# A change to a kernel

A Trainium2 kernel in raw Bass. Each change is traced through the code before it is run; then its result is given, and at the end why.

## The inputs

From the reference program:

~~~python
kernel_name = 'mk_flamingo_gated_d2_seqx_r8_51db41'
~~~

The reference program's inputs, by name, type and shape:

~~~text
x: float32 [4, 256, 256]
ctx_1024: float32 [4, 256, 128]
g_xattn: float32 [2]
g_ffn: float32 [2]
L0_xattn_in_proj_w: float32 [256, 128]
L0_xattn_conv_w: float32 [256, 4]
L0_xattn_conv_b: float32 [256]
L0_xattn_x_proj_w: float32 [40, 256]
L0_xattn_dt_proj_w: float32 [256, 8]
L0_xattn_dt_proj_b: float32 [256]
L0_xattn_A_log: float32 [256, 16]
L0_xattn_D: float32 [256]
L0_ffn_sw1: float32 [2, 256, 176]
L0_ffn_sb1: float32 [2, 176]
L0_ffn_sw2: float32 [2, 176, 256]
L0_ffn_sb2: float32 [2, 256]
L0_ffn_rw1: float32 [32, 256, 176]
L0_ffn_rb1: float32 [32, 176]
L0_ffn_rw2: float32 [32, 176, 256]
L0_ffn_rb2: float32 [32, 256]
L0_ffn_router_w: float32 [256, 32]
L0_ffn_router_b: float32 [32]
L1_xattn_Wq: float32 [128, 128]
L1_xattn_bq: float32 [128]
L1_xattn_Wk: float32 [128, 128]
L1_xattn_bk: float32 [128]
L1_ffn_Wr: float32 [16, 256]
L1_ffn_bias: float32 [16]
L1_ffn_Wg: float32 [16, 256, 128]
L1_ffn_Wu: float32 [16, 256, 128]
L1_ffn_Wd: float32 [16, 128, 256]
L1_ffn_sWg: float32 [256, 128]
L1_ffn_sWu: float32 [256, 128]
L1_ffn_sWd: float32 [128, 256]
~~~

## The kernel

This version passes the check below. Parts that the changes do not touch are left out, as marked.

~~~python
from contextlib import ExitStack
import concourse.bass as bass
from concourse import mybir
from concourse.alu_op_type import AluOpType as ALU
F32 = mybir.dt.float32
BF16 = mybir.dt.bfloat16
F16 = mybir.dt.float16
I32 = mybir.dt.int32
U32 = mybir.dt.uint32
ACT = mybir.ActivationFunctionType
AX = mybir.AxisListType
P = 128
# ... lines 13 to 23 left out
        self.w1_in = new("w1_in")
# ... lines 25 to 73 left out
class LayerSemaphores:
    def __init__(self, new, i):
        self.xn_out = new(f"xn_out_l{i}")
        self.logits_psum = new(f"logits_psum_l{i}")
        self.shifted = new(f"shifted_l{i}")
        self.exped = new(f"exped_l{i}")
        self.chosen_made = new(f"chosen_made_l{i}")
        self.rank_psum = new(f"rank_psum_l{i}")
        self.hot_made = new(f"hot_made_l{i}")
        self.map_used = new(f"map_used_l{i}")
        self.tok_made = new(f"tok_made_l{i}")
        self.sh_psum = new(f"sh_psum_l{i}")
        self.sh_made = new(f"sh_made_l{i}")
        self.base_psum = new(f"base_psum_l{i}")
        self.based = new(f"based_l{i}")
class RouteSemaphores:
    def __init__(self, new):
        self.owner_made = new("owner_made")
        self.owner_psum = new("owner_psum")
        self.owner_ready = new("owner_ready")
# ... lines 94 to 96 left out
        self.last_psum = new("last_psum")
        self.last_made = new("last_made")
class LoopSemaphores:
    def __init__(self, new):
        self.xgT_psum = new("xgT_psum")
        self.xgT_made = new("xgT_made")
# ... lines 103 to 110 stand in the diff
        self.gathered0 = new("gathered0")
        self.gathered1 = new("gathered1")
        self.gathered2 = new("gathered2")
        self.gathered3 = new("gathered3")
        self.y_out0 = new("y_out0")
        self.y_out1 = new("y_out1")
# ... lines 117 to 119 left out
        self.y_out = [self.y_out0, self.y_out1, self.y_out2, self.y_out3]
# ... lines 121 to 124 left out
class AttentionSemaphores:
    def __init__(self, new):
# ... lines 127 to 143 left out
        self.wgu_in = new("wgu_in")
# ... lines 145 to 157 left out
class Layer:
    def __init__(self, i, done, slot_done, fetch_done, direct, spare, E, K, tiles, s, rows, y_rows, logits, cut, above, chosen, key,
                 row_i, tile_i, slot_i, tile_h, slot_f):
        self.i = i
        self.done = done
        self.slot_done = slot_done
        self.fetch_done = fetch_done
        self.direct = direct
        self.spare = spare
        self.E = E
        self.K = K
        self.tiles = tiles
# ... lines 170 to 173 left out
        self.cut = cut
# ... lines 175 to 182 left out
def flamingo_two_layer_kernel(nc, io, out):
    B, L, DM = io["x"].shape
# ... lines 185 to 189 left out
    E0, _, H0 = io["L0_ffn_rw1"].shape
    NSH = io["L0_ffn_sw1"].shape[0]
    E1, _, H1 = io["L1_ffn_Wg"].shape
    K0, K1 = 6, 2
    T = B * L
    NT = T // P
    HH = H0 // 2
    TILES0 = (T * K0 + E0 * (P - 1)) // P
    TILES1 = (T * K1 + E1 * (P - 1)) // P
    CH = 2 * L
    NB = DS * 2
# ... lines 201 to 212 stand in the diff
        def semaphore(name):
            return stack.enter_context(nc.semaphore(name))
        bank = stack.enter_context(nc.psum_tensor("bank", [P, 8, 512], F32))
        xn_rows0 = nc.dram_tensor("xn_rows0", [P + T, DM + E0], F32, kind="Internal").ap()
        xn_rows1 = nc.dram_tensor("xn_rows1", [P + T, DM + E1], F32, kind="Internal").ap()
        y_rows0 = nc.dram_tensor("y_rows0", [TILES0 * P, DM], F32, kind="Internal").ap()
        y_rows1 = nc.dram_tensor("y_rows1", [TILES1 * P, DM], F32, kind="Internal").ap()
        ident = sb("ident", [P, P])
        eye3 = sb("eye3", [P, NB], BF16)
        before = sb("before", [P, P], BF16)
# ... lines 223 to 234 left out
        xs = sb("xs", [P, NT, DM])
# ... lines 236 to 250 left out
        wr_rows = sb("wr_rows", [E1, DM])
        rbias1 = sb("rbias1", [P, E1])
        sw1 = sb("sw1", [P, NSH * 2, H0])
        b1_rows = sb("b1_rows", [E0, H0])
        b1T = sb("b1T", [HH, 2, E0])
        sb1 = sb("sb1", [HH, NSH, 2])
# ... lines 257 to 261 left out
        w1 = sb("w1", [P, E0, 2, H0], on=r1)
# ... lines 263 to 286 left out
        wgu = sb("wgu", [P, E1 * 2, 2, H1], on=r2)
        wd = sb("wd", [P, E1, DM], on=r2)
        r2.close()
        hold2 = sb("hold2", [P, E0 * 2 * DM])
        r3 = ExitStack()
# ... lines 292 to 294 left out
        sz = sb("sz", [P, NT, DM], on=r3)
# ... lines 296 to 325 left out
        inflow = sb("inflow", [P, 2, 2, CH], on=r3b)
        state = sb("state", [P, 2, CH], on=r3b)
        prod = sb("prod", [P, 2, 2, CH], on=r3b)
        r3b.close()
        r3.close()
        r3 = ExitStack()
# ... lines 332 to 344 stand in the diff
        wsum = sb("wsum", [P, NT], on=r3)
        wall = sb("wall", [P, NT], on=r3)
        wrec = sb("wrec", [P, NT], on=r3)
        wcol = sb("wcol", [P, 4], on=r3)
        chosen = sb("chosen", [P, NT, E0], BF16, on=r3)
        ntiles = sb("ntiles", [P, E0], on=r3)
# ... lines 351 to 369 left out
        xg_late = sb("xg_late", [P, LATE, DM + E0], on=r3h)
# ... lines 371 to 373 left out
        cut = sb("cut", [P, NT, E0 + 8 - K0], on=r3h)
        r3h.close()
        r3h = ExitStack()
        xg_mid = sb("xg_mid", [P, MID, DM + E0], on=r3h)
# ... lines 378 to 385 left out
        kT = sb("kT", [P, T], on=r3e)
        r3e.close()
        r3e = ExitStack()
        tile_hot = sb("tile_hot", [P, NT, K0, TILES0], F16, on=r3e)
        r3e.close()
# ... lines 391 to 397 stand in the diff
        r3.close()
        def flat(t, n, start=0):
            ap = t[:]
            if len(ap.shape) > 2:
                names = " ".join("abcde"[:len(ap.shape) - 1])
                ap = ap.rearrange(f"p {names} -> p ({names})")
            return ap[:, start:start + n]
        def cols(p):
            return slice(p * CH, (p + 1) * CH)
        s = MambaSemaphores(semaphore)
        lp = LoopSemaphores(semaphore)
        route = RouteSemaphores(semaphore)
        norm = NormSemaphores(semaphore)
        layers = []
        for i, (E, K, tiles, H) in enumerate(((E0, K0, TILES0, H0), (E1, K1, TILES1, H1))):
# ... lines 413 to 419 stand in the diff
                above=flat(above, NT * E).rearrange("p (j e) -> p j e", e=E),
                chosen=flat(chosen, NT * E), key=flat(key, NT * E).rearrange("p (j e) -> p j e", e=E),
                row_i=flat(row_i, NT * K).rearrange("p (j k) -> p j k", k=K),
                tile_i=flat(tile_i, NT * K), slot_i=flat(slot_i, NT * K),
                tile_h=flat(tile_h, NT * K).rearrange("p (j k) -> p j k", k=K),
                slot_f=flat(slot_f, NT * K).rearrange("p (j k) -> p j k", k=K),
            ))
        a = AttentionSemaphores(semaphore)
# ... lines 428 to 443 stand in the diff
            return 16 * (ly.slot_done[t % R] + t // R + n)
        norm_order = [("moe0", j) for j in range(NT)]
        COMBINE_STEPS = NT + 2
        def combine_norms(j):
            return ([("attention", j - 1)] if 1 <= j <= NT else []) + ([("moe1", j - 2)] if j >= 2 else [])
# ... lines 449 to 453 left out
        by_dve = [[(j, k) for j in range(NT) for k in range(ly.K) if (j, k) not in by_act[ly.i]] for ly in layers]
        MAP_LAG = 2
        map_order = []
        for ly in layers:
# ... lines 458 to 476 left out
        LOGIT_BANKS = ((5, 3), (0, 0))
        RANK_AT = ((7, 0), (6, 0))
        COUNT_AT = ((7, NT * E0), (7, 0))
        BASE_BANK = ((5, 6, 3, 2), (3, 4, 5, 6))
# ... lines 481 to 492 left out
        def _(sp):
# ... lines 494 to 503 left out
            ):
                sp.dma_start(dst, src, allow_slow_non_contiguous=True).then_inc(s.mamba_in, 16)
# ... lines 506 to 510 left out
            def load_w1(q):
                e = slice(q * quarter, (q + 1) * quarter)
                sp.dma_start(w1[:, e].rearrange("p e k h -> p (e k) h"),
                             io["L0_ffn_rw1"][e].rearrange("e (k p) h -> p (e k) h", p=P)).then_inc(s.w1_in, 16)
            for q in range(4):
# ... lines 516 to 518 left out
                sp.dma_start(w2[0:HH, e].rearrange("p e k d -> p (e k) d"),
                             io["L0_ffn_rw2"][e].rearrange("e (k p) d -> p (e k) d", p=HH)).then_inc(s.w2_in, 16)
            sp.dma_start(w2[HH:HH + 1, :, 1, :], io["L0_ffn_rb2"].unsqueeze(0)).then_inc(s.w2_in, 16)
# ... lines 522 to 528 left out
            ):
                sp.dma_start(dst, src, allow_slow_non_contiguous=True).then_inc(s.l0_in, 16)
# ... lines 531 to 533 left out
            ):
                sp.dma_start(dst, src, allow_slow_non_contiguous=True).then_inc(s.att_in, 16)
# ... lines 536 to 539 left out
            ):
                sp.dma_start(dst, src).then_inc(s.l1_in, 16)
            sp.wait_ge(s.ctxT_made, 2)
            for rows in (xn_rows0, xn_rows1):
                sp.dma_start(rows[0:P, :], flat(ctxT, rows.shape[1])).then_inc(lp.filled, 16)
# ... lines 545 to 552 left out
            def store_normed(ly, j, src, stored):
                sp.wait_ge(norm.normed, moe_norm(ly, j))
                sp.dma_start(ly.rows[P + j * P:P + (j + 1) * P, 0:DM], src).then_inc(stored, 16)
            def store_weights(ly):
                sp.wait_ge(route.weights_made, ly.i + 1)
                sp.dma_start(ly.rows.rearrange("(j p) d -> p j d", p=P)[:, 1:, DM:], ly.above).then_inc(ly.s.xn_out, 16)
            for ly in layers:
# ... lines 560 to 576 left out
                for t in range(ly.tiles + 1):
                    if t < ly.tiles:
                        sp.wait_ge(lp.y_made, ly.done + t + 1)
                        sp.dma_start(ly.y_rows[t * P:(t + 1) * P, :], yt[:, t % R, :]).then_inc(lp.y_out[t % R], 16)
                    if t >= 1:
                        sp.wait_ge(lp.y_out[(t - 1) % R], slot_count(ly, t - 1, 1))
                        sp.sem_inc(lp.stored, 1)
                if ly.i == 0:
                    sp.wait_ge(lp.y_psum, ly.done + ly.tiles)
                    for e in (slice(0, E1 // 2), slice(E1 // 2, E1)):
                        for k in range(2):
                            for g, name in enumerate(("L1_ffn_Wg", "L1_ffn_Wu")):
                                sp.dma_start(wgu[:].rearrange("p (e k) g i -> p e k g i", k=2)[:, e, k, g, :],
                                             io[name][e].rearrange("e (k p) i -> k p e i", p=P)[k]).then_inc(a.wgu_in, 16)
                        sp.dma_start(wd[:, e], io["L1_ffn_Wd"][e].rearrange("e i d -> i e d")).then_inc(a.wgu_in, 16)
# ... lines 592 to 596 left out
        def _(pool):
# ... lines 598 to 630 left out
            def step(p, t, slot):
                for h in range(2):
# ... lines 633 to 636 left out
                    pool.tensor_tensor(inflow[:, slot, h], du[:, h, cols(p)], b_sb[:, slot],
                                       ALU.mult).then_inc(s.inflow_made, 1)
            for h in range(2):
                pool.wait_ge(s.delta_made, h + 1)
                pool.tensor_tensor(du[:, h, cols(0)], delta[:, h, cols(0)], cu[:, h, cols(0)],
                                   ALU.mult).then_inc(s.du_made, 1)
# ... lines 643 to 659 left out
            pool.memset(shT_late[64:HH + 1], 1.0).then_inc(a.shT_ones, 1)
            for ly in layers:
                ls = ly.s
                if ly.i == 1:
                    for c in range(2):
                        h = sh_tanh[:, cols(c)]
                        pool.wait_ge(a.sh_gated, c + 1)
                        pool.tensor_tensor(h, h, sh_gate[:, cols(c)], ALU.mult).then_inc(a.sh_half, 1)
                        pool.wait_ge(a.sh_half, 3 * c + 1)
                        pool.tensor_tensor(h, h, sh_gate[:, cols(c)], ALU.add).then_inc(a.sh_half, 1)
                        pool.wait_ge(a.sh_half, 3 * c + 2)
                        pool.tensor_tensor(shT1[:, cols(c)], h, sh_up[:, cols(c)], ALU.mult).then_inc(a.sh_half, 1)
# ... lines 672 to 675 left out
                masked = ly.logits[:, :, 0:ly.E]
                pool.tensor_tensor(masked, ly.above, ly.chosen.rearrange("p (j e) -> p j e", e=ly.E),
                                   ALU.mult).then_inc(route.weights_masked, 1)
                pool.wait_ge(route.weights_scaled, ly.i + 1)
                pool.tensor_tensor(ly.above, masked, wrec[:].unsqueeze(2).to_broadcast([P, NT, ly.E]),
                                   ALU.mult).then_inc(route.weights_made, 1)
# ... lines 682 to 684 left out
                else:
                    pool.wait_ge(ls.xn_out, 16 * (NT + 1))
                pool.wait_ge(lp.filled, 16 * FILLS)
                pool.wait_ge(ls.tok_made, 1)
                for t in range(ly.tiles):
                    if t == HELD:
# ... lines 691 to 698 stand in the diff
                pool.wait_ge(route.last_made, 2 * ly.i + 2)
                for k in range(ly.K):
                    for j in range(NT):
                        last = pool.value_load(last_i[0:1, j * 8 + k:j * 8 + k + 1], min_val=ly.done + 1,
                                               max_val=ly.done + ly.tiles)
                        rows = bass.IndirectOffsetOnAxis(ap=ly.row_i[:, j, k:k + 1], axis=0)
                        if k < ly.direct:
                            if k:
                                pool.wait_ge(lp.acc_in[j], 16 * k)
                            else:
                                pool.wait_ge(ls.based, NT)
                            pool.wait_ge(lp.stored, last)
                            pool.indirect_dma_start(xs[:, j, :], None, ly.y_rows, rows,
                                                    compute_op=ALU.add).then_inc(lp.acc_in[j], 16)
# ... lines 713 to 719 stand in the diff
                                                    ).then_inc(lp.gathered[t % R], 16)
        @block.scalar
        def _(act):
            for i in range(2):
                if i == 0:
                    act.wait_ge(s.consts, 3)
                act.wait_ge(s.ctxT_psum, i + 1)
                act.copy(ctxT[:, 2 * i:2 * i + 2, TAPS - 1:],
                         bank[:, i].rearrange("p (b l) -> p b l", b=2)).then_inc(s.ctxT_made, 1)
            act.wait_ge(s.wcT_psum, 1)
            act.copy(flat(wcT, CH), bank[:, 2]).then_inc(s.wcT_made, 1)
            act.wait_ge(s.gates_in, 32)
            act.activation(gates[:], gates_raw[:], ACT.Tanh).then_inc(s.gates_made, 1)
            act.wait_ge(s.hcb_made, 1)
            def tanh_u(q):
# ... lines 735 to 738 left out
                act.activation(th[:, h], bank[:, CONV_BANK[q]], ACT.Tanh, bias=hcb[:, h:h + 1],
                               scale=0.5).then_inc(s.th_made, 1)
            def tanh_z(i):
                act.wait_ge(s.z_normed, 2 * i + 2)
                act.activation(ln_v[:, i], flat(sz, CH, i * CH), ACT.Tanh, scale=0.5).then_inc(s.z_th, 1)
# ... lines 744 to 751 left out
            for p in range(2):
                act.wait_ge(s.xp_psum, p + 1)
                act.copy(dtl[:, cols(p)], bank[0:DR, 1 + p]).then_inc(s.dtl_made, 1)
                if p >= 1:
                    act.wait_ge(s.parts_made, 4 * p)
                act.copy(part16[:], bank[:, 1 + p]).then_inc(s.hi_made, 1)
                act.copy(bcp[NB:2 * NB, cols(p)], bank[NB:2 * NB, 1 + p]).then_inc(s.hi_made, 1)
                for q in (2 * p, 2 * p + 1):
                    h = q % 2
                    act.wait_ge(s.dpre_psum, q + 1)
                    act.activation(exp_v[:, q], bank[:, CONV_BANK[q]], ACT.Abs, bias=dtb[:, h:h + 1]).then_inc(s.abs_made, 1)
                    act.activation(delta[:, h, cols(p)], bank[:, CONV_BANK[q]], ACT.Relu,
                                   bias=dtb[:, h:h + 1]).then_inc(s.abs_made, 1)
                    act.wait_ge(s.abs_made, 2 * q + 2)
                    act.activation(exp_v[:, q], exp_v[:, q], ACT.Exp, scale=-1.0).then_inc(s.exp_made, 1)
            act.wait_ge(s.z_made, 4)
            for q in range(4):
                act.wait_ge(s.exp_made, q + 1)
                act.activation(ln_v[:, q], exp_v[:, q], ACT.Ln, bias=1.0).then_inc(s.ln_made, 1)
# ... lines 771 to 775 left out
            def step(p, t, m, slot):
# ... lines 777 to 779 left out
                act.copy(b_sb[:, slot], bank[:, 1]).then_inc(s.b_copied, 1)
                for h in range(2):
                    if not (isinstance(t, int) and t < 1):
                        act.wait_ge(s.scanned, 2 * (t - 1) + h + 1)
                    act.activation(decay_of(h)[:, :, 1:],
                                   delta[:, h, cols(p)].rearrange("p (b l) -> p b l", b=2)[:, :, 1:],
                                   ACT.Exp, scale=a_of[:, h, bass.ds(m, 1), slot]).then_inc(s.decay_made, 1)
            act.wait_ge(s.region_free, 1)
            act.wait_ge(s.a_made, 2)
            def shared_hidden(n):
# ... lines 790 to 793 left out
                act.activation((shTA, shT_late)[c][0:HH, em], bank[0:HH, HIDDEN_BANK[n]], ACT.Relu,
                               bias=sb1[:, em // 2, em % 2:em % 2 + 1]).then_inc(layers[0].s.sh_made, 1)
# ... lines 796 to 800 left out
            for i in range(DS):
                step(1, DS + i, i // 2, i % 2)
                if i in (7, 8):
                    act.wait_ge(norm.early_var, 2)
                    for j in (2 * (i - 7), 2 * (i - 7) + 1):
                        act.activation(xnA[:, j, :], xs[:, j, :], ACT.Identity, bias=shift0[:, j:j + 1],
                                       scale=rstd[:, j:j + 1]).then_inc(norm.normed, 1)
# ... lines 808 to 818 left out
            def deviation(n):
                j = norm_order[n - 1][1]
                act.wait_ge(norm.var_found, n)
                act.activation(std[:, j:j + 1], meanvar[:, j, 1:2], ACT.Sqrt, bias=eps[:]).then_inc(norm.std_found, 1)
# ... lines 823 to 828 left out
            def shared_copied(c):
                ls = layers[1].s
                for g, dst in enumerate((sh_gate, sh_up)):
                    act.wait_ge(ls.sh_psum, 2 * c + g + 1)
                    act.copy(dst[:, cols(c)], bank[:, 3 + g]).then_inc(a.sh_copied, 1)
            def act_choice(ly, n):
# ... lines 835 to 838 left out
                act.activation(slot_hot[:, slot, :], iota_f[:], ACT.Abs, bias=ly.slot_f[:, j, k:k + 1],
                               scale=-1.0).then_inc(a.act_hot_made, 1)
                act.wait_ge(a.act_hot_made, 2 * n + 1)
                act.activation(slot_hot[:, slot, :], slot_hot[:, slot, :], ACT.Relu, bias=tokid[:, j + 1:j + 2],
                               scale=minus_tok[:, j:j + 1]).then_inc(a.act_hot_made, 1)
            for ly in layers:
                ls = ly.s
                if ly.i == 1:
                    for c in range(4):
# ... lines 848 to 850 left out
                        act.activation((qT, kT)[c // 2][:, cols(c % 2)], bank[:, (5, 6, 7, 0)[c]], ACT.Identity,
                                       bias=bqk[:, c // 2:c // 2 + 1]).then_inc(a.qk_made, 1)
                    for n in range(2 * B + 1):
                        if n < 2 * B:
# ... lines 855 to 857 left out
                            act.activation(att[:, n % 2], bank[:, 5 + n % 2, 0:L], ACT.Exp, bias=att_neg[:, n:n + 1],
                                           accum_out=att_sum[:, n:n + 1]).then_inc(a.aexp_made, 1)
                        if n >= 1:
                            i = n - 1
                            act.wait_ge(a.attT_psum, i + 1)
                            act.copy(attT[:, i // 2, :, (i % 2) * P:(i % 2 + 1) * P],
# ... lines 864 to 870 left out
                    for c in range(2):
                        shared_copied(c)
                        act.wait_ge(a.sh_copied, 2 * c + 2)
                        act.activation(sh_tanh[:, cols(c)], sh_gate[:, cols(c)], ACT.Tanh, scale=0.5
# ... lines 875 to 892 left out
                    for n in range(NSH * 2 - 1, len(by_act[0])):
                        act_choice(ly, n)
                def transpose_out(t):
                    act.wait_ge(lp.xgT_psum, ly.done + t + 1)
                    if t >= 2:
# ... lines 898 to 930 stand in the diff
            pe.wait_ge(s.ctx_in, 16)
            for j in range(NT):
                mm = pe.transpose(bank[:, j // 4, (j % 4) * P:(j % 4 + 1) * P], ctx_nat[:, j, :], ident[:])
                if j % 4 == 3:
                    mm.then_inc(s.ctxT_psum, 1)
            pe.wait_ge(s.wcv_made, 2 * TAPS)
            for k in range(TAPS):
                for h in range(2):
                    c = (k % 2) * 2 + h
                    mm = pe.transpose(bank[:, 2 + k // 2, c * P:(c + 1) * P], wcv[:, h, k, :], ident[:])
# ... lines 941 to 943 left out
            for h in range(2):
                pe.transpose(bank[:, 4, h * (DR + NB):(h + 1) * (DR + NB)], xpw[:, h * P:(h + 1) * P],
                             ident[0:DR + NB, 0:DR + NB])
                mm = pe.transpose(bank[0:DR, 4, (1 + h) * P:(2 + h) * P], dtw[:, h, :], ident[:])
# ... lines 948 to 967 left out
            def broadcast_b(p, t, m, slot):
                if not (isinstance(t, int) and t < 1):
                    pe.wait_ge(s.b_copied, t)
                pe.matmul(bank[:, 1], pick[:, bass.ds(m, 1), slot].to_broadcast([P, P]), bcp[:, cols(p)],
# ... lines 972 to 1072 left out
            def router_logits(ly, j):
# ... lines 1074 to 1076 left out
                dst = bank[:, LOGIT_BANKS[ly.i][1], at_j * ly.E:(at_j + 1) * ly.E]
# ... lines 1078 to 1095 left out
            def shared_out(ly, j):
                dst = bank[:, BASE_BANK[ly.i][j // 2], j % 2 * DM:(j % 2 + 1) * DM]
                if ly.i == 0:
# ... lines 1099 to 1103 left out
                    for em in range(NSH * 2):
                        K = HH + em % 2
# ... lines 1106 to 1110 left out
            for ly in layers:
# ... lines 1112 to 1120 left out
                else:
                    pe.wait_ge(s.att_in, 64)
                    pe.wait_ge(s.l1_in, 80)
                    pe.wait_ge(lp.y_made, layers[0].tiles)
# ... lines 1125 to 1186 left out
                for n, (j, k) in enumerate(map_order[ly.i]):
# ... lines 1188 to 1192 left out
                    pe.matmul(bank[:, 0, 0:ly.tiles], slot_hot[:, map_slot(ly, j, k), :],
                              tile_hot[:, j, k, 0:ly.tiles],
                              start=n == 0, stop=n == NT * ly.K - 1).then_inc(ls.map_used, 1)
# ... lines 1196 to 1206 left out
                pe.wait_ge(route.owner_made, ly.i + 1)
                pe.transpose(bank[0:1, 7, 0:P], owner[:], ident[:]).then_inc(route.owner_psum, 1)
                pe.transpose(bank[0:NT * 8, 1, 0:P], flat(top, NT * 8), ident[:]).then_inc(route.last_psum, 1)
                if ly.i == 1:
                    pe.wait_ge(a.sh_half, 6)
                for j in range((5, 4)[ly.i], NT):
                    shared_out(ly, j)
                    if j == NT - 2:
                        pe.wait_ge(route.last_made, 2 * ly.i + 1)
                        pe.transpose(bank[0:1, 1, 2 * P:2 * P + NT * 8], least[:], ident[0:NT * 8, 0:NT * 8]
                                     ).then_inc(route.last_psum, 1)
                def rows_in(t):
                    pe.wait_ge(lp.gathered[t % R], fetch_count(ly, t, 1))
                    if t >= 2:
                        pe.wait_ge(lp.xgT_made, ly.done + t - 1)
                    for k in range(2):
                        mm = pe.transpose(bank[:, t % 2, k * P:(k + 1) * P], ring_slot(ly, t)[:, k * P:(k + 1) * P],
                                          ident[:])
# ... lines 1225 to 1252 stand in the diff
                        pe.wait_ge(lp.y_made, ly.done + t - 1)
                    dst = bank[:, 6 + t % 2, 0:DM]
                    if ly.i == 0:
                        pe.matmul(dst, hidT[0:HH, t % 2, 0], w2[0:HH, bass.ds(e, 1), 0, :], start=True, stop=False)
# ... lines 1257 to 1263 stand in the diff
                pe.wait_ge(route.owner_ready, ly.i + 1)
                if ly.i == 0:
                    pe.wait_ge(s.w1_in, 64)
                    pe.wait_ge(s.w2_in, 80)
                else:
                    pe.wait_ge(a.wgu_in, 160)
                rows_in(0)
# ... lines 1271 to 1287 stand in the diff
                ins.then_inc(s.dve_step, 1)
                steps[0] += 1
                dve.wait_ge(s.dve_step, steps[0])
            steps = [0]
            dve.wait_ge(s.mamba_in, 128)
            for h in range(2):
                for k in range(TAPS):
                    dve.tensor_scalar(wcv[:, h, k, :], wip[:, h, :], cw[:, h, k:k + 1], None,
                                      ALU.mult).then_inc(s.wcv_made, 1)
            dve.tensor_scalar(hcb[:], cb[:], 0.5, None, ALU.mult).then_inc(s.hcb_made, 1)
            dve.memset(wxT[:, :, DR:NB], 0.0).then_inc(s.xw_made, 1)
            dve.wait_ge(s.wcT_psum, 2)
            dve.tensor_copy(flat(wcT, CH, CH), bank[:, 3]).then_inc(s.wcT_made, 1)
# ... lines 1301 to 1313 left out
            dve.tensor_scalar(vareps[:], meanvar[:, :, 1], EPS_LN, None, ALU.add).then_inc(s.var_made, 1)
            dve.wait_ge(s.consts, 2)
            for h in range(2):
                dve.tensor_scalar(dg[:, h, :], ident[:], dsk[:, h:h + 1], None, ALU.mult).then_inc(s.dg_made, 1)
            dve.wait_ge(s.hcb_made, 1)
            def silu_u(q):
                p, h = q // 2, q % 2
                dve.wait_ge(s.th_made, q + 1)
                link(dve.tensor_scalar(cu[:, h, cols(p)], bank[:, CONV_BANK[q]], 0.5, hcb[:, h:h + 1],
                                       ALU.mult, ALU.add))
                dve.scalar_tensor_tensor(cu[:, h, cols(p)], th[:, h], 1.0, cu[:, h, cols(p)],
                                         ALU.add, ALU.mult).then_inc(s.u_made, 1)
            def silu_z(i):
                dve.wait_ge(s.z_th, i + 1)
                dve.scalar_tensor_tensor(flat(sz, CH, i * CH), ln_v[:, i], 1.0, flat(sz, CH, i * CH),
                                         ALU.add, ALU.mult).then_inc(s.z_made, 1)
            silu_u(0)
            dve.wait_ge(s.rstd_made, 1)
            for j in range(NT):
                dve.tensor_scalar(sz[:, j, :], xs[:, j, :], meanvar[:, j, 0:1], rstd[:, j:j + 1],
                                  ALU.subtract, ALU.mult).then_inc(s.z_normed, 1)
# ... lines 1335 to 1353 left out
            for q in range(5):
                if q < 4:
# ... lines 1356 to 1358 left out
                    dve.tensor_scalar(th[:, q % 2], exp_v[:, q], 1.0, -1.0, ALU.add, ALU.add).then_inc(s.w_made_1, 1)
                if q >= 1:
                    dve.wait_ge(s.low_made, q)
                    d = softplus_part(q - 1)
                    dve.tensor_tensor(d, d, th[:, (q - 1) % 2], ALU.add).then_inc(s.low_added, 1)
            for q in range(5):
                if q < 4:
# ... lines 1366 to 1368 left out
                    dve.tensor_tensor(d, d, ln_v[:, q], ALU.add).then_inc(s.delta_made, 1)
                if q >= 3:
                    h, part_of = (q - 1) % 2, cols((q - 1) // 2)
                    dve.wait_ge(s.delta_made, q)
                    dve.tensor_tensor(du[:, h, part_of], delta[:, h, part_of], cu[:, h, part_of],
                                      ALU.mult).then_inc(s.du2_made, 1)
# ... lines 1375 to 1378 left out
            def step(p, t, slot):
                for h in range(2):
# ... lines 1381 to 1384 left out
                    dve.tensor_tensor_scan(state[:, h], bank[:, DECAY_BANK[h]],
                                           inflow[:, slot, h], 0.0, ALU.mult, ALU.add).then_inc(s.scanned, 1)
                for h in range(2):
# ... lines 1388 to 1392 left out
                    dve.tensor_tensor(prod[:, slot, h], state[:, h], bank[:, 3],
                                      ALU.mult).then_inc(s.prod_made, 1)
# ... lines 1395 to 1409 left out
            def norm_out(j, rstd_made):
                dve.wait_ge(s.dve_step, rstd_made)
                dve.tensor_scalar(xn[:, j, :], xs[:, j, :], meanvar[:, j, 0:1], rstd[:, j:j + 1],
                                  ALU.subtract, ALU.mult).then_inc(norm.normed, 1)
            def early_shift():
                dve.wait_ge(norm.std_found, NT // 2)
                dve.scalar_tensor_tensor(shift0[:], meanvar[:, 0:NT // 2, 0], -1.0, rstd[:, 0:NT // 2],
                                         ALU.mult, ALU.mult).then_inc(norm.early_var, 1)
            def gate(p):
                dve.wait_ge(s.z_made, 4)
                for h in range(2):
                    dve.wait_ge(s.y_summed, 2 * (p + 1) * DS - 1 + h)
                    z = sz[:, 4 * p + h:4 * p + 4:2, :]
                    dve.tensor_tensor(z, z, bank[:, Y_BANK[p][h]].rearrange("p (b l) -> p b l", b=2),
                                      ALU.mult).then_inc(s.gated, 1)
            def mix(p, b):
                j = 4 * p + 2 * b
                dve.wait_ge(s.mix_psum, 2 * p + b + 1)
                dve.scalar_tensor_tensor(flat(xs, CH, j * DM), bank[:, Y_BANK[p][b]], hg[:, 0:1],
                                         flat(xs, CH, j * DM), ALU.mult, ALU.add).then_inc(s.x1_made, 1)
            def take_logits(ly, j0, n, b):
                dve.tensor_tensor(ly.logits[:, j0:j0 + n, 0:ly.E],
                                  bank[:, b, 0:n * ly.E].rearrange("p (j e) -> p j e", e=ly.E),
                                  (rbias0, rbias1)[ly.i][:].unsqueeze(1).to_broadcast([P, n, ly.E]),
                                  ALU.add).then_inc(norm.taken, 1)
# ... lines 1435 to 1462 left out
            for i in range(DS):
# ... lines 1464 to 1472 left out
                if i == 4:
# ... lines 1474 to 1476 left out
                    dve.tensor_scalar(vareps[:, 0:NT // 2], meanvar[:, 0:NT // 2, 1], EPS_LN, None,
                                      ALU.add).then_inc(norm.early_var, 1)
# ... lines 1479 to 1506 left out
            def add_attention(i):
                dve.wait_ge(a.att_psum, i + 1)
                dve.scalar_tensor_tensor(xs[:, i, :], bank[:, 5 + i % 2, 0:L], gates[:, 1:2], xs[:, i, :],
                                         ALU.mult, ALU.add).then_inc(a.x3_made, 1)
            def add_choice(ly, j, k):
# ... lines 1512 to 1518 left out
                dve.tensor_tensor(xs[:, j, :], xs[:, j, :], choice_slot(ly, j, k), ALU.add).then_inc(lp.added, 1)
# ... lines 1520 to 1541 left out
            for ly in layers:
                ls = ly.s
                if ly.i == 1:
                    dve.memset(ly.logits[:, :, E1:], LOWEST)
                    dve.wait_ge(a.wqkT_psum, 1)
                    dve.tensor_copy(flat(wqkT, 2 * P), bank[:, 5, 0:2 * P]).then_inc(a.wqkT_made, 1)
                    dve.tensor_copy(flat(router1, 2 * E1), bank[:, 5, 2 * P:2 * P + 2 * E1]).then_inc(a.wqkT_made, 1)
                    for n in range(2 * B + 1):
# ... lines 1550 to 1553 left out
                        if n >= 1:
# ... lines 1555 to 1558 left out
                            dve.tensor_scalar(att[:, i % 2], att[:, i % 2], att_rec[:, i:i + 1], None,
                                              ALU.mult).then_inc(a.att_made, 1)
# ... lines 1561 to 1565 left out
                E, K = ly.E, ly.K
# ... lines 1567 to 1597 left out
                dve.tensor_copy(flat(tile_h, NT * K), ly.tile_i)
                link(dve.tensor_copy(flat(slot_f, NT * K), ly.slot_i))
                for j in range(NT):
                    if j == 4:
                        dve.wait_ge(route.weights_masked, ly.i + 1)
                        if ly.i == 1:
                            dve.tensor_reduce(wall[:], ly.above, AX.X, ALU.add)
                        link(dve.tensor_reduce(wsum[:], ly.logits[:, :, 0:E], AX.X, ALU.add))
                        if ly.i == 1:
                            link(dve.scalar_tensor_tensor(wsum[:], wall[:], 1e-9, wsum[:], ALU.mult, ALU.add))
                        link(dve.reciprocal(wrec[:], wsum[:]))
                        dve.tensor_scalar(wrec[:], wrec[:], (gates[:, 2:3], hg_moe[:, 1:2])[ly.i], None,
                                          ALU.mult).then_inc(route.weights_scaled, 1)
                    dve.tensor_tensor(tile_hot[:, j, 0:K, 0:ly.tiles],
                                      iota_h[:, 0:ly.tiles].unsqueeze(1).to_broadcast([P, K, ly.tiles]),
                                      ly.tile_h[:, j, :].unsqueeze(2).to_broadcast([P, K, ly.tiles]),
                                      ALU.is_equal).then_inc(ls.hot_made, 1)
                    for k in range(K):
# ... lines 1616 to 1620 left out
                        dve.tensor_scalar(slot_hot[:, map_slot(ly, j, k), :], iota_h[:], ly.slot_f[:, j, k:k + 1],
                                          tokid[:, j + 1:j + 2], ALU.is_equal, ALU.mult).then_inc(ls.hot_made, 1)
                    if j == 0:
                        link(dve.tensor_scalar(ended[:, 0:E], tile_end[:, 0:E], tokid[:, 0:1], None, ALU.is_le))
                        link(dve.tensor_reduce(owner[:], ended[:, 0:E], AX.X, ALU.add))
                        dve.tensor_scalar(owner[:], owner[:], float(E - 1), None, ALU.min).then_inc(route.owner_made, 1)
                dve.wait_ge(ls.map_used, NT * K)
                dve.tensor_scalar(tok_of[:, 0:ly.tiles], bank[:, 0, 0:ly.tiles], tokid[:, 0:1], None,
                                  ALU.max).then_inc(ls.tok_made, 1)
                dve.wait_ge(route.owner_psum, ly.i + 1)
                dve.tensor_copy(owner_i[:], bank[0:1, 7, 0:P]).then_inc(route.owner_ready, 1)
                if ly.i == 0:
                    dve.memset(hidT[64:HH + 1], 1.0).then_inc(a.hidT_ones, 1)
                dve.wait_ge(route.last_psum, 2 * ly.i + 1)
                dve.tensor_reduce(least[:], bank[0:NT * 8, 1, 0:P], AX.X, ALU.min).then_inc(route.last_made, 1)
                for j in range((2, 0)[ly.i], NT):
                    add_base(ly, j)
                dve.wait_ge(route.last_psum, 2 * ly.i + 2)
                link(dve.tensor_scalar(last_i[:], bank[0:1, 1, 2 * P:2 * P + NT * 8], -1.0,
                                       float(ROW_TOP + P * (ly.done + 1)), ALU.mult, ALU.add))
# ... lines 1641 to 1647 stand in the diff
                    dve.tensor_scalar(yt[:, t % R, :], bank[:, 6 + t % 2, 0:DM], wcol[:, t % 4:t % 4 + 1], None,
# ... lines 1649 to 1674 stand in the diff
_OUT = ((4, 256, 256), "float32")
def kernel(**inputs):
    import numpy as _np
    import concourse.bacc as _bacc
    from concourse.bass_utils import run_bass_kernel_spmd as _run
    nc = _bacc.Bacc("TRN2", target_bir_lowering=False, num_devices=1)
    arrays, io = {}, {}
    for name, value in inputs.items():
        value = _np.ascontiguousarray(value)
        arrays[f"in_{name}"] = value
        io[name] = nc.dram_tensor(f"in_{name}", value.shape, mybir.dt.from_np(value.dtype), kind="ExternalInput").ap()
# ... lines 1686 to 1689 left out
~~~

## The check

Each version is built for the chip and then run in the instruction-level simulator with its race detector on. The run must end, and the outputs must be finite and agree with the reference within bounds. A version can fail by a data race, a semaphore race, a deadlock, NaN or inf, wrong values, a read of memory that it has not written, or a refusal by the build. The simulator fills memory that was never written with NaN and refuses most reads of bytes that still belong to an earlier tile.

## Change 1, to the kernel above

~~~diff
--- before.py
+++ after.py
@@ -103,8 +103,8 @@
         self.h_psum = new("h_psum")
         self.gate_made = new("gate_made")
         self.half_made = new("half_made")
-        self.hid_made = new("hid_made")
-        self.hidT_psum = new("hidT_psum")
+        self.row_freed = new("row_freed")
+        self.staged = new("staged")
         self.hidT_made = new("hidT_made")
         self.y_psum = new("y_psum")
         self.y_made = new("y_made")
@@ -201,12 +201,11 @@
     DVE_SLOTS, ACT_SLOTS = 16, 8
     R = 4
     assert DC == P and DI == 2 * P and DM == 2 * P and L == 2 * P and B == 4 and H1 == P
-    MAIN, MID, LATE = 26, 5, 7
-    RING = MAIN + MID + LATE
-    HELD = 19
+    MAIN, MID, LATE = 24, 5, 7
+    RINGS = (MAIN + MID + LATE, MAIN + MID)
+    HELD = 16
     DIRECT = 4
-    SPARE0 = 46
-    assert TILES1 <= MAIN + MID
+    SPARE0 = 44
     with ExitStack() as stack:
         def sb(name, shape, dt=F32, on=stack):
             return on.enter_context(nc.sbuf_tensor(name, shape, dt))
@@ -332,13 +331,13 @@
         attT = sb("attT", [P, B, 2, L], on=r3)
         r3g = ExitStack()
         xn = sb("xn", [P, NT, DM], on=r3g)
-        sb("xn_gap", [P, 3584], on=r3g)
+        sb("xn_gap", [P, 2816], on=r3g)
         shT_late = sb("shT_late", [HH + 1, NSH * 2, CH], on=r3g)
         r3g.close()
         r3g = ExitStack()
         xg = sb("xg", [P, MAIN, DM + E0], on=r3g)
         r3g.close()
-        hold5 = sb("hold5", [P, 7680], on=r3)
+        hold5 = sb("hold5", [P, 6912], on=r3)
         logits = sb("logits", [P, NT, E0 + 8 - K0], on=r3)
         top = sb("top", [P, NT, 8], on=r3)
         above = sb("above", [P, NT, E0], on=r3)
@@ -391,7 +390,8 @@
         hold4 = sb("hold4", [P, 2 * T], on=r3c)
         r3c.close()
         xgT = sb("xgT", [P, 2, 2, P], on=r3)
-        hid = sb("hid", [P, 2, DM], on=r3)
+        hid = sb("hid", [P, 2, H1], on=r3)
+        staged_w = sb("staged_w", [P, 2, 4 * P], on=r3)
         gate_th = sb("gate_th", [P, 2, H1], on=r3)
         hidT = sb("hidT", [P, 2, 2, P], on=r3)
         yt = sb("yt", [P, R, DM], on=r3)
@@ -413,7 +413,7 @@
             layers.append(Layer(
                 i=i, done=(0, TILES0)[i], slot_done=[(0, (TILES0 - 1 - r) // R + 1)[i] for r in range(R)],
                 fetch_done=[(0, (TILES0 + (K0 - DIRECT) * NT - 1 - r) // R + 1)[i] for r in range(R)],
-                direct=(DIRECT, 0)[i], spare=(SPARE0, 0)[i], E=E, K=K, tiles=tiles, s=LayerSemaphores(semaphore, i),
+                direct=(DIRECT, 0)[i], spare=(SPARE0, 2)[i], E=E, K=K, tiles=tiles, s=LayerSemaphores(semaphore, i),
                 rows=(xn_rows0, xn_rows1)[i], y_rows=(y_rows0, y_rows1)[i],
                 logits=flat(logits, NT * (E + 8 - K)).rearrange("p (j e) -> p j e", e=E + 8 - K),
                 cut=flat(cut, NT * (E + 8 - K)).rearrange("p (j e) -> p j e", e=E + 8 - K),
@@ -428,16 +428,21 @@
         ring = ([xg[:, n, :] for n in range(MAIN)] + [xg_mid[:, n, :] for n in range(MID)]
                 + [xg_late[:, n, :] for n in range(LATE)])
         def ring_slot(ly, t):
-            return ring[t % RING][:, 0:DM + ly.E]
+            return ring[t % RINGS[ly.i]][:, 0:DM + ly.E]
         def expert(engine, ly, t):
             return nc.values_load(owner_i[0:1, t:t + 1], engines=(engine,), min_val=0, max_val=ly.E - 1,
                                   skip_runtime_bounds_check_because="VectorE clamped it to the experts")
+        def stage_weights(eng, copy, ly, t):
+            width = (2 * H0, 4 * H1)[ly.i]
+            w = (w1[:].rearrange("p e k h -> p e (k h)"), wgu[:].rearrange("p (e k) g i -> p e (k g i)", k=2))[ly.i]
+            e = expert(eng, ly, t)
+            copy(staged_w[:, t % 2, 0:width], w[:, bass.ds(e, 1), :]).then_inc(lp.staged, 1)
         def fetch_count(ly, t, n):
             return 16 * (ly.fetch_done[t % R] + t // R + n)
         def choice_fetch(ly, j, k):
             return ly.tiles + (k - ly.direct) * NT + j
         def choice_slot(ly, j, k):
-            return ring[(ly.spare + choice_fetch(ly, j, k) - ly.tiles) % RING][:, 0:DM]
+            return ring[(ly.spare + choice_fetch(ly, j, k) - ly.tiles) % RINGS[ly.i]][:, 0:DM]
         def choices_added(ly, j, k):
             return (0, (K0 - DIRECT) * NT)[ly.i] + choice_fetch(ly, j, k) - ly.tiles + 1
         def slot_count(ly, t, n):
@@ -691,8 +696,8 @@
                         pool.wait_ge(ls.based, NT)
                     if t >= R:
                         pool.wait_ge(lp.gathered[t % R], fetch_count(ly, t, 0))
-                    if t >= RING:
-                        pool.wait_ge(lp.hid_made, ly.done + t - RING + 1)
+                    if t >= RINGS[ly.i]:
+                        pool.wait_ge(lp.row_freed, ly.done + t - RINGS[ly.i] + 1)
                     pool.indirect_dma_start(ring_slot(ly, t), None, ly.rows,
                                             bass.IndirectOffsetOnAxis(ap=tok_of[:, t:t + 1], axis=0)
                                             ).then_inc(lp.gathered[t % R], 16)
@@ -713,7 +718,7 @@
                         else:
                             t = choice_fetch(ly, j, k)
                             if t == ly.tiles:
-                                pool.wait_ge(lp.hid_made, ly.done + ly.spare + (ly.K - ly.direct) * NT)
+                                pool.wait_ge(lp.row_freed, ly.done + ly.spare + (ly.K - ly.direct) * NT)
                             pool.wait_ge(lp.gathered[t % R], fetch_count(ly, t, 0))
                             pool.wait_ge(lp.stored, last)
                             pool.indirect_dma_start(choice_slot(ly, j, k), None, ly.y_rows, rows
@@ -898,33 +903,35 @@
                         act.wait_ge(lp.h_psum, ly.done + t - 1)
                     act.copy(flat(xgT, 2 * P, (t % 2) * 2 * P), bank[:, t % 2, 0:2 * P]).then_inc(lp.xgT_made, 1)
                 def hidden_out(t):
-                    e = expert(mybir.EngineType.Activation, ly, t) if ly.i == 0 else None
-                    act.wait_ge(lp.hidT_psum, ly.done + t + 1)
+                    e = expert(mybir.EngineType.Activation, ly, t)
+                    act.wait_ge(lp.h_psum, ly.done + t + 1)
                     if t >= 2:
                         act.wait_ge(lp.y_psum, ly.done + t - 1)
-                    if ly.i == 0:
-                        for k in range(2):
-                            act.activation(hidT[0:HH, t % 2, k], bank[0:HH, 4 + t % 2, k * P:(k + 1) * P], ACT.Relu,
-                                           bias=b1T[0:HH, k, bass.ds(e, 1)]).then_inc(lp.hidT_made, 1)
-                    else:
-                        act.copy(hidT[:, t % 2, 0], bank[:, 4 + t % 2, 0:P]).then_inc(lp.hidT_made, 2)
+                    for m in range(2):
+                        act.activation(hidT[0:HH, t % 2, m], bank[0:HH, 2 + t % 4, m * P:(m + 1) * P], ACT.Relu,
+                                       bias=b1T[0:HH, m, bass.ds(e, 1)]).then_inc(lp.hidT_made, 1)
+                def gate_out(t):
+                    act.wait_ge(lp.h_psum, ly.done + t + 1)
+                    if t >= 2:
+                        act.wait_ge(lp.half_made, t - 1)
+                    act.activation(gate_th[:, t % 2], bank[:, 2 + t % 4, 0:H1], ACT.Tanh,
+                                   scale=0.5).then_inc(lp.gate_made, 1)
                 if ly.i == 0:
                     act.wait_ge(a.hidT_ones, 1)
                     act.wait_ge(s.b1_made, 1)
                     act.wait_ge(route.owner_ready, ly.i + 1)
+                if ly.i == 1:
+                    act.wait_ge(a.wgu_in, 160)
+                    act.wait_ge(route.owner_ready, 2)
+                    for t in range(2):
+                        stage_weights(mybir.EngineType.Activation, act.copy, ly, t)
                 transpose_out(0)
                 for t in range(ly.tiles):
                     if t + 1 < ly.tiles:
                         transpose_out(t + 1)
-                    if ly.i == 1:
-                        act.wait_ge(lp.h_psum, ly.done + t + 1)
-                        if t >= 2:
-                            act.wait_ge(lp.hid_made, ly.done + t - 1)
-                        act.activation(gate_th[:, t % 2], bank[:, 2 + t % 2, 0:H1], ACT.Tanh,
-                                       scale=0.5).then_inc(lp.gate_made, 1)
-                    if t >= 1:
-                        hidden_out(t - 1)
-                hidden_out(ly.tiles - 1)
+                    (hidden_out, gate_out)[ly.i](t)
+                    if ly.i == 1 and t + 2 < ly.tiles:
+                        stage_weights(mybir.EngineType.Activation, act.copy, ly, t + 2)
         @block.tensor
         def _(pe):
             pe.wait_ge(s.consts, 2)
@@ -1225,28 +1232,18 @@
                     mm.then_inc(lp.xgT_psum, 1)
                 def up(t, e):
                     pe.wait_ge(lp.xgT_made, ly.done + t + 1)
-                    if t >= 2:
-                        pe.wait_ge(lp.hid_made, ly.done + t - 1)
-                    for k in range(2):
-                        if ly.i == 0:
-                            mm = pe.matmul(bank[:, 2 + t % 2, 0:H0], xgT[:, t % 2, k], w1[:, bass.ds(e, 1), k, :],
-                                           start=k == 0, stop=k == 1)
-                        else:
-                            w = wgu[:].rearrange("p (e k) g i -> p e k (g i)", k=2)
-                            mm = pe.matmul(bank[:, 2 + t % 2, 0:2 * H1], xgT[:, t % 2, k], w[:, bass.ds(e, 1), k, :],
-                                           start=k == 0, stop=k == 1)
+                    pe.wait_ge(lp.staged, ly.done + t + 1)
+                    if t >= 4:
+                        pe.wait_ge(lp.hidT_made, 2 * (ly.done + t - 3))
+                    w = staged_w[:, t % 2]
+                    for m in range(2):
+                        for k in range(2):
+                            if ly.i == 0:
+                                dst, at = bank[0:HH, 2 + t % 4, m * P:(m + 1) * P], k * H0 + m * HH
+                            else:
+                                dst, at = bank[:, 2 + t % 4, m * P:(m + 1) * P], (2 * k + m) * H1
+                            mm = pe.matmul(dst, w[:, at:at + (HH, H1)[ly.i]], xgT[:, t % 2, k], start=k == 0, stop=k == 1)
                     mm.then_inc(lp.h_psum, 1)
-                def hidden_in(t):
-                    pe.wait_ge(lp.hid_made, ly.done + t + 1)
-                    if t >= 2:
-                        pe.wait_ge(lp.hidT_made, 2 * (ly.done + t - 1))
-                    if ly.i == 0:
-                        for k in range(2):
-                            mm = pe.transpose(bank[0:HH, 4 + t % 2, k * P:(k + 1) * P],
-                                              hid[:, t % 2, k * HH:(k + 1) * HH], ident[:])
-                    else:
-                        mm = pe.transpose(bank[:, 4 + t % 2, 0:P], hid[:, t % 2, 0:H1], ident[:])
-                    mm.then_inc(lp.hidT_psum, 1)
                 def down(t, e):
                     pe.wait_ge(lp.hidT_made, 2 * (ly.done + t + 1))
                     if t >= 2:
@@ -1257,7 +1254,7 @@
                         mm = pe.matmul(dst, hidT[0:HH + 1, t % 2, 1], w2[0:HH + 1, bass.ds(e, 1), 1, :],
                                        start=False, stop=True)
                     else:
-                        mm = pe.matmul(dst, hidT[:, t % 2, 0], wd[:, bass.ds(e, 1), :], start=True, stop=True)
+                        mm = pe.matmul(dst, flat(hidT, P, t % 4 * P), wd[:, bass.ds(e, 1), :], start=True, stop=True)
                     mm.then_inc(lp.y_psum, 1)
                 PE = mybir.EngineType.PE
                 pe.wait_ge(ls.tok_made, 1)
@@ -1271,17 +1268,16 @@
                 pe.wait_ge(ls.based, NT)
                 pe.wait_ge(route.last_made, 2 * ly.i + 2)
                 owners = {0: expert(PE, ly, 0)}
-                for t in range(ly.tiles + 2):
+                lag = (1, 2)[ly.i]
+                for t in range(ly.tiles + lag):
                     if t + 1 < ly.tiles:
                         rows_in(t + 1)
                     if t < ly.tiles:
                         up(t, owners[t])
                     if t + 1 < ly.tiles:
                         owners[t + 1] = expert(PE, ly, t + 1)
-                    if 1 <= t <= ly.tiles:
-                        hidden_in(t - 1)
-                    if t >= 2:
-                        down(t - 2, owners.pop(t - 2))
+                    if t >= lag:
+                        down(t - lag, owners.pop(t - lag))
         @block.vector
         def _(dve):
             def link(ins):
@@ -1641,7 +1637,12 @@
                 dve.tensor_scalar(last_i[:], last_i[:], P.bit_length() - 1, None,
                                   ALU.logical_shift_right).then_inc(route.last_made, 1)
                 dve.wait_ge(route.owner_ready, ly.i + 1)
+                if ly.i == 0:
+                    dve.wait_ge(s.w1_in, 64)
+                    for t in range(2):
+                        stage_weights(mybir.EngineType.DVE, dve.tensor_copy, ly, t)
                 def y_out(t):
+                    dve.wait_ge(lp.row_freed, ly.done + t + 1)
                     dve.wait_ge(lp.y_psum, ly.done + t + 1)
                     if t >= R:
                         dve.wait_ge(lp.y_out[t % R], slot_count(ly, t, 0))
@@ -1649,26 +1650,29 @@
                                       ALU.mult).then_inc(lp.y_made, 1)
                 for t in range(ly.tiles):
                     v = t % 2
-                    if t >= 2:
-                        dve.wait_ge(lp.hidT_psum, ly.done + t - 1)
                     e = expert(mybir.EngineType.DVE, ly, t)
-                    dve.wait_ge(lp.h_psum, ly.done + t + 1)
+                    if ly.i == 0:
+                        dve.wait_ge(lp.h_psum, ly.done + t + 1)
+                    else:
+                        dve.wait_ge(lp.gate_made, t + 1)
+                        dve.scalar_tensor_tensor(hid[:, v, 0:H1], gate_th[:, v], 1.0, bank[:, 2 + t % 4, 0:H1],
+                                                 ALU.add, ALU.mult).then_inc(lp.half_made, 1)
                     if t >= 4:
                         dve.wait_ge(lp.y_made, ly.done + t - 3)
-                    dve.tensor_copy(wcol[:, t % 4:t % 4 + 1], ring_slot(ly, t)[:, bass.ds(e + DM, 1)])
-                    if ly.i == 0:
-                        dve.tensor_copy(hid[:, v, 0:H0], bank[:, 2 + v, 0:H0]).then_inc(lp.hid_made, 1)
-                    else:
-                        dve.wait_ge(lp.gate_made, t + 1)
-                        dve.scalar_tensor_tensor(hid[:, v, 0:H1], gate_th[:, v], 1.0, bank[:, 2 + v, 0:H1],
-                                                 ALU.add, ALU.mult).then_inc(lp.half_made, 1)
+                    dve.tensor_copy(wcol[:, t % 4:t % 4 + 1], ring_slot(ly, t)[:, bass.ds(e + DM, 1)]
+                                    ).then_inc(lp.row_freed, 1)
+                    if ly.i == 0 and t + 2 < ly.tiles:
+                        stage_weights(mybir.EngineType.DVE, dve.tensor_copy, ly, t + 2)
+                    if ly.i == 1:
                         dve.wait_ge(lp.half_made, t + 1)
-                        dve.tensor_tensor(hid[:, v, 0:H1], hid[:, v, 0:H1], bank[:, 2 + v, H1:2 * H1],
-                                          ALU.mult).then_inc(lp.hid_made, 1)
-                    if t >= 2:
-                        y_out(t - 2)
-                y_out(ly.tiles - 2)
-                y_out(ly.tiles - 1)
+                        if t >= 4:
+                            dve.wait_ge(lp.y_psum, ly.done + t - 3)
+                        dve.tensor_tensor(flat(hidT, P, t % 4 * P), hid[:, v, 0:H1], bank[:, 2 + t % 4, P:2 * P],
+                                          ALU.mult).then_inc(lp.hidT_made, 2)
+                    if t >= 1 + ly.i:
+                        y_out(t - 1 - ly.i)
+                for t in range(ly.tiles - 1 - ly.i, ly.tiles):
+                    y_out(t)
             for k in range(K1):
                 for j in range(NT):
                     add_choice(layers[1], j, k)
~~~

### Trace

1. Hunks in order.
   - Semaphores: `hid_made` and `hidT_psum` go; `row_freed` and `staged` come.
   - Constants: MAIN 26 to 24; per-layer `RINGS`, 36 and 29; HELD 19 to 16; SPARE0 46 to 44; the TILES1 assert goes.
   - SBUF: `xn_gap` and `hold5` shrink, `hid` becomes [P,2,H1], `staged_w` is new.
   - Layer 1 spare becomes 2; ring helpers use `RINGS`; `stage_weights` is added.
   - Pool: two waits move to `row_freed`.
   - ACT: `hidden_out` reads banks 2..5, `gate_out` is new, and it stages weights in layer 1.
   - PE: `up` produces the transposed hidden, `hidden_in` goes, `down` lags by 1 or 2.
   - DVE: stages layer 0, copies `wcol` with an increment, writes `hidT` in layer 1.

2. Space. `hold5` loses 768 words, 3072 bytes. `hid` goes from 2·256·4 = 2048 bytes to 1024. `staged_w` adds 2·512·4 = 4096. The net is 4096 − 1024 − 3072 = 0, so the final extent does not grow.

3. Does the HELD rule still protect `shT_late`? If E0 is 16 a row is 272 words, 1088 bytes. `xn` plus gap end at (2048+2816)·4 = 19456. Rows 0..15 end at 17408, below that, and the pool waits `ls.based` at t == 16. The 24 rows use 26112 bytes, within `hold5`'s 27648. Old values give 30720 for `hold5`, so both reductions are consistent.

4. Ring wrap, layer 0. The old spare and wait (46+16 = 62) fit TILES0 = 63, which E0 = 16 gives. Choices now use (44+n) % 36, slots 8..23, last owned by tiles 44..59. The wait is `row_freed` 60. Tiles 60..62 sit in 24..26, outside the choice slots. A fetch at t = 36 waits for 1, the first tile's release.

5. Layer 1: the old assert allowed TILES1 up to 31. At 31, tiles 29 and 30 reuse slots 0 and 1 after `row_freed` done+1 and done+2. Choices use slots 2..17 after done+18, so spare 2 removes the overlap that spare 0 would have had.

6. Does `row_freed` also cover PE's reads of the row? The DVE copy follows `h_psum` in layer 0 and `gate_made` in layer 1. `gate_made` follows ACT's `h_psum` wait. `up(t)` follows `xgT_made`, which follows the transposes. Both readers are finished at the increment.

7. Weight staging, layer 0. DVE waits `s.w1_in` 64 and `owner_ready`, then writes slots 0 and 1. `up(0)` waits `staged` 1. Trip t waits `h_psum` t+1 before writing t+2 into the same slot, so PE has finished with it. The last staging is t = 60 for tile 62. SP's layer 1 weights go into `w2`'s space, not the `w1` that staging reads, and only after `y_psum` 63, which is behind every staging read.

8. Layer 1 staging is by ACT, after `a.wgu_in` 160 (2·(4+1) = 10 transfers) and `owner_ready` 2. Then `gate_out(t)` waits `h_psum` before t+2 is staged. `staged` changes incrementer from DVE to ACT, but ACT starts behind DVE's layer 1 `owner_ready`, issued after DVE has waited for all layer 0 `y_psum`. The counts cannot mix.

9. Does `staged_w` overlie something that lives in layer 1 until `based`? It lies in the space freed by `r3c.close()`, and ACT stages before `based`. Of the other tenants of that space `kT` and `tile_hot` are printed and `qT` is left out, so this is not fully settled.

10. The `up` layout. Layer 0: `at = k*H0 + m*HH` selects HH columns of the k half; the output is [HH, tokens], the form that `hidden_in` used to produce. Layer 1: `(2k+m)*H1` matches `(k g i)`, m = 0 the gate and m = 1 the up part. Each m group closes before the next starts in its bank; the Trainium skill's PSUM page says a start clears only bits, so the first group's data stays.

11. PSUM reuse: banks 2..5 by t % 4. `up(4)` waits `hidT_made` 2·(done+1). In layer 0 both ACT reads of tile 0 have incremented by then; in layer 1 DVE's final multiply adds 2 after the gate read. Before trip 0, PE waits `ls.based` NT, so base reads of banks 2..6 are over. ACT and DVE never share a bank at once in layer 1, since DVE waits `gate_made`.

12. `hidT` slots. Layer 0: `y_psum` done+t−1 frees t−2. Layer 1 has four slots from `flat(hidT, P, t % 4 * P)`; at t ≥ 4 DVE waits `y_psum` done+t−3, which frees t−4. Layer 0's ones row is waited by `hidT_ones`.

13. A guard was removed: DVE used to wait `hidT_psum` before rewriting `hid`. Could the multiply of trip t still read `hid[v]` when trip t+2 writes it? Trip t+1 waits `half_made` t+2, incremented by an instruction behind that multiply. The Trainium skill's PSUM page calls VectorE's queue strict FIFO, so the earlier multiply is behind that wait. `gate_th` is guarded by `half_made` t−1.

14. `wcol`: `y_out(t)` now waits `row_freed` done+t+1, and the rewrite waits `y_made` done+t−3. Both close.

15. Deadlock run, layer 0. PE trip t: `rows_in(t+1)`, `up(t)`, `down(t-1)`. DVE trip 0 waits `h_psum` 1 and stages tile 2; trip 1 then asks for `y_psum` 1, issued in PE trip 1 after `up(1)`, whose weights were staged before the loop. ACT `transpose_out(t+1)` needs `rows_in(t+1)` and `up(t-1)`. At the tail PE trip 63 runs `down(62)` and DVE's final `y_out(62)` matches.

16. Layer 1: DVE trip t runs `y_out(t-2)`, needing `down(t-2)` in PE trip t. That needs `hidT_made` of t−2, already issued. The last two `y_out` match PE's two extra trips. No cycle appears.

17. Operand form. `copy(staged_w[:, t % 2, 0:width], w[:, bass.ds(e, 1), :])` pairs [P, width] with [P, 1, width]. The counts match, and the passing matmuls take such a dynamic slice as an operand beside a flat output. For a copy, the Trainium skill does not say whether equal rank is required. Memory and dtype are legal for both engines.

18. Weighing: no printed line gives a race, cycle or wrong index. The riskiest new access is the reuse of `staged_w`, closed by the `h_psum` wait before each restaging. Remaining doubts are the rank of the copy and the partly hidden tenants beneath `staged_w`. The forecast is a pass.

Verdict before the run: it passes the check (chance of passing: 70 in 100).

### Result

The version passed the check. It also gave the right result on a Trainium2 chip.

## Why change 1 passed

A near version failed with a data race:

~~~text
RaceCondition: Single-core race (core 0)
WRITE(xg) without proper synchronization with prior op WRITE(xg) that updates gathered1 to 512, but this WRITE only waited on gathered1 >= 496. Both are SDMA packets (numbered per (queue, engine) ring, over the whole run, in the order their producers registered them): prior is packets on SWDGE queue 0 (qPoolDynamic) engines 0,1,2,3,4,5,6,7,8,9,10,11,12,13,14,15 (#156 on engine 0); current is packets on SWDGE queue 0 (qPoolDynamic) engines 0,1,2,3,4,5,6,7,8,9,10,11,12,13,14,15 (#158 on engine 0): same ring (engine 0), but no packet from #156 up to (not including) #158 carries DMB or WB, and a b [cut]
[cut]
~~~

From that version to this one:

~~~diff
--- before.py
+++ after.py
@@ -414,5 +414,5 @@
                 i=i, done=(0, TILES0)[i], slot_done=[(0, (TILES0 - 1 - r) // R + 1)[i] for r in range(R)],
                 fetch_done=[(0, (TILES0 + (K0 - DIRECT) * NT - 1 - r) // R + 1)[i] for r in range(R)],
-                direct=(DIRECT, 0)[i], spare=(SPARE0, 0)[i], E=E, K=K, tiles=tiles, s=LayerSemaphores(semaphore, i),
+                direct=(DIRECT, 0)[i], spare=(SPARE0, 2)[i], E=E, K=K, tiles=tiles, s=LayerSemaphores(semaphore, i),
                 rows=(xn_rows0, xn_rows1)[i], y_rows=(y_rows0, y_rows1)[i],
                 logits=flat(logits, NT * (E + 8 - K)).rearrange("p (j e) -> p j e", e=E + 8 - K),
~~~

The riskiest spot is where layer 1's choice rows land. `RINGS[1]` is 24 + 5 = 29. The near version's message fixes the sizes: tile 29 needs 16·(`fetch_done` + 7 + 1) = 512, so `fetch_done[1]` is 24. That fits `TILES0` 79 (`E0` 32). The gathers before it number 79 + 32 + 16 + 29 = 156, the message's own id. #158 is two later, choice fetch 31, so `TILES1` is 31.

With spare 0, that first choice took slot (0 + 31 − 31) % 29 = 0, which tile 29 had just refilled. Its only release wait was `row_freed` done + 16, which covers tiles 0 to 15. Pool had waited 496 on `gathered1` before tile 29; it does not wait for 512 until choice fetch 33, two fetches too late.

Spare 2 gives slots 2 to 17, last owned by tiles 2 to 17, all freed at done + 18; tiles 29 and 30 keep slots 0 and 1. In the kernel before the change, spare 0 was safe because `RING` was 38 and 31 tiles never wrapped.

The rule is on the skill's DMA page: sharing an engine or queue does not order two DMAs; make the issuing engine wait on the first one's full completion semaphore before it issues the dependent one. The message agrees. The near version on a chip: not run.

The trace in hindsight. The forecast was right. Step 5 decided it: spare 2 "removes the overlap that spare 0 would have had". The false steps come from assuming `E0` 16; it is 32.

Step 3: "The 24 rows use 26112 bytes"; it is 24·1152 = 27648, filling `hold5` exactly, and 16 rows end at 18432, below 19456. Step 4: "TILES0 = 63" is 79; "Tiles 60..62 sit in 24..26", but tiles 60..78 take 24..35 and 0..6, still clear of 8..23. Step 7: "t = 60 for tile 62" is 76 for 78; "`y_psum` 63" is 79. Step 15: "PE trip 63 runs `down(62)`" is trip 79, `down(78)`.

Step 9 rested partly on left-out lines and step 17 on an unknown builder rule; the pass settles both for this build.

To carry over. When a change shortens a gather ring so that tiles now wrap, recompute which tile last fills each slot reused for later fetches, and check that the release wait covers that tile rather than the slot's first owner.
